# A change to a kernel

A Trainium2 kernel in raw Bass. Each change is traced through the code before it is run; then its result is given, and at the end why.

## The inputs

The reference program's inputs, by name, type and shape:

~~~text
x: float32 [6250, 256]
src: int32 [100000]
dst: int32 [100000]
edge_attr_8: float32 [100000, 8]
edge_type_8: int32 [100000]
L0_gnn_Wq: float32 [256, 256]
L0_gnn_Wk: float32 [256, 256]
L0_gnn_Wv: float32 [256, 256]
L0_gnn_Wo: float32 [256, 256]
L0_ffn_W1: float32 [256, 1024]
L0_ffn_b1: float32 [1024]
L0_ffn_Wg: float32 [1024, 8]
L0_ffn_bg: float32 [8]
L0_ffn_Wd: float32 [8, 1024, 256]
L0_ffn_bd: float32 [8, 256]
L1_gnn_W: float32 [8, 256, 256]
L1_gnn_attn_src: float32 [8, 32]
L1_gnn_attn_dst: float32 [8, 32]
L1_ffn_router_w: float32 [8, 256]
L1_ffn_w1: float32 [8, 256, 256]
L1_ffn_b1: float32 [8, 256]
L1_ffn_w2: float32 [8, 256, 256]
L1_ffn_b2: float32 [8, 256]
~~~

## The kernel

This version passes the check below. Parts that the changes do not touch are left out, as marked.

~~~python
from contextlib import ExitStack
import concourse.bass as bass
from concourse import mybir
ALU = mybir.AluOpType
ACT = mybir.ActivationFunctionType
AX = mybir.AxisListType
F32 = mybir.dt.float32
BF16 = mybir.dt.bfloat16
I32 = mybir.dt.int32
U32 = mybir.dt.uint32
P = 128
N, FEAT, HEADS = 6250, 256, 8
DH = FEAT // HEADS
E = 100000
RELS = 8
# ... lines 16 to 24 left out
IT = 16
PAIRS = IT // 2
# ... lines 27 to 39 left out
TOP = 2
# ... lines 41 to 43 left out
QSCALE = float(DH) ** 0.5
LN_EPS = 1e-5
NUMC = FEAT + HEADS
# ... lines 47 to 66 left out
def constants(nc, m):
    with ExitStack() as ctx:
# ... lines 69 to 74 left out
        def _(pool):
# ... lines 76 to 80 left out
            pool.iota(hm[:, :], pattern=[[128, 2], [-DH, 8]], base=0, channel_multiplier=1).then_inc(s["raw"], 1)
# ... lines 82 to 85 left out
        def _(dve):
# ... lines 87 to 90 left out
            dve.tensor_copy(m.ident_b[:, :], m.ident[:, :])
# ... lines 92 to 94 left out
            link(dve.tensor_scalar(hf[:, :], hf[:, :], DH - 0.5, None, ALU.is_lt))
            link(dve.tensor_tensor(m.hmask[:, :], m.hmask[:, :], hf[:, :], ALU.mult))
def shared(nc, ctx, m):
# ... lines 98 to 101 left out
    m.ident_b = sb("ident_b", [P, P], BF16)
# ... lines 103 to 115 left out
def need(eng, sem, value):
    if not isinstance(value, int) or value > 0:
        eng.wait_ge(sem, value)
# ... lines 119 to 130 left out
def attention_layer(nc, m, d):
# ... lines 132 to 134 left out
    RING = 3
# ... lines 136 to 138 left out
    SUMS = 2
    ROW = 2 * FEAT + HEADS
    assert BANKS == RING and PAIRS % BANKS == 2
    with ExitStack() as ctx:
        s = sems(nc, m, "attn", "staged far masks turned turned_sb q_rows product reduced st_turned biased scan rows row_sums rows_l "
                 "cols most neg exp w_turned w_copied rows_f fac_in fac_out fac_less factor rescaled rescale weighted moved sums added "
# ... lines 145 to 148 left out
        KV = sb("KV", [P, RING * IT, ROW], F32)
        stage = sb("stage", [P, RING * IT], I32)
        OHB = sb("OHB", [P, IT, P], BF16)
        far = sb("far", [P, 4, P], F32)
        OHT = sb("OHT", [P, IT, P], F32)
# ... lines 154 to 159 left out
        bias = sb("bias", [P, RING, P], F32)
        lw = sb("lw", [1, RING, HEADS * IT + 1], F32)
        lb = sb("lb", [1, RING, HEADS, IT], F32)
        carry = sb("carry", [1, HEADS, IT], F32)
        ahead = sb("ahead", [1, HEADS * IT], F32)
        back = sb("back", [1, HEADS * IT + 1], F32)
        fac = sb("fac", [1, 4, HEADS], F32)
        FAC = sb("FAC", [P, HEADS], F32)
        TP = [ctx.enter_context(nc.psum_tensor(f"attn_TP{i}", [P, 1024], BF16)) for i in range(2)]
        QP = [ctx.enter_context(nc.psum_tensor(f"attn_QP{i}", [P, 2 * FEAT], F32)) for i in range(BANKS)]
        CH = ctx.enter_context(nc.psum_tensor("attn_CH", [P, 512], F32))
        SP = [ctx.enter_context(nc.psum_tensor(f"attn_SP{i}", [P, 512], F32)) for i in range(SUMS)]
        T, W = CH[:, 0:P], CH[:, P:2 * P]
        row_f, row_l = CH[0:1, 2 * P:3 * P], CH[0:1, 3 * P:4 * P]
        col_f, col_l, pfac = CH[:, P:P + 1], CH[:, P + 1:P + 2], CH[:, 2 * P:2 * P + HEADS]
        query = lambda blk: m.node[:, bass.ds(blk * NUMC + NUMC, FEAT)]
        def blocks_of(g, engine):
            return nc.values_load_multi_w_load_instructions(m.block_of[0:1, bass.ds(g * PAIRS, PAIRS)], engines=[engine], min_val=0,
                                                            max_val=LAST_BLOCK, skip_runtime_bounds_check_because="each is a pair's "
                                                            "block number")[1]
        with nc.Block() as block:
            @block.sync
            def _(sp):
                def body(k, i, turn):
                    if has(k, G):
                        need(sp, s["rows_f"], (k - RING + 1) * 3)
                        sp.dma_start(runs[:, i, :],
                                     d["runs"][bass.ds(k * IT, IT), :].unsqueeze(0).to_broadcast([HEADS, IT, 3 * P])).then_inc(runs_in[i], 16)
# ... lines 188 to 191 left out
                        every_head = lambda row: row[:, 0:IT - 1].unsqueeze(1).to_broadcast([1, HEADS, IT - 1])
# ... lines 193 to 199 left out
            def _(pool):
                def body(k, i, turn):
                    if has(k, G):
                        pool.wait_ge(s["staged"], k + 1)
                        for u in range(IT):
                            if u % 2 == 0:
                                need(pool, s["sums"], (k - RING) * PAIRS + (u // 2 + 1))
                            pool.indirect_dma_start(out=KV[:, i * IT + u, 0:2 * FEAT], out_offset=None, in_=d["kv_tab"][:, :],
# ... lines 208 to 211 left out
            def _(act):
                def restage(k, i):
                    if has(k, G):
                        act.copy(stage[:, i * IT:(i + 1) * IT], m.idx_src[:, bass.ds(k * IT, IT)]).then_inc(s["staged"], 1)
                def to_sbuf(k, q):
                    if has(k, G):
                        need(act, s["q_rows"], (k - 1) * PAIRS + (2 * q + 2))
                        act.wait_ge(s["turned"], k * QUADS + (q + 1))
                        act.copy(OHT[:, 4 * q:4 * q + 4, :].rearrange("p a b -> p (a b)"), TP[q % 2][:, 0:512]).then_inc(s["turned_sb"], 1)
                def move_masks(k, i, q):
                    if has(k, G):
                        act.wait_ge(s["reduced"], k * PAIRS + (2 * q + 2))
                        act.copy(KV[:, i * IT + 4 * q:i * IT + 4 * q + 4, 0:P], OHB[:, 4 * q:4 * q + 4, :]).then_inc(s["moved"], 1)
                def distances(k, q):
                    if has(k, G):
                        need(act, s["masks"], k * QUADS + q)
                        for n in range(4):
                            act.activation(far[:, n, :], m.iota_f[:, :], ACT.Abs, scale=-1.0,
                                           bias=m.dst_in[:, bass.ds(k * IT + 4 * q + n, 1)]).then_inc(s["far"], 1)
                def masks(k, q):
                    if has(k, G):
# ... lines 233 to 235 left out
                        act.activation(OHB[:, 4 * q:4 * q + 4, :], far[:, :, :], ACT.Relu, scale=-1.0, bias=1.0).then_inc(s["masks"], 1)
                def body(k, i, turn):
# ... lines 238 to 253 left out
                    if has(g, G):
# ... lines 255 to 259 left out
                        act.copy(KV[:, j * IT:(j + 1) * IT, 2 * FEAT:ROW], W.rearrange("p (h s) -> p s h", s=IT)).then_inc(s["w_copied"], 1)
# ... lines 261 to 264 left out
                    if has(g, G):
                        act.wait_ge(s["factor"], g + 1)
                        act.copy(FAC[:, :], pfac).then_inc(s["rescaled"], 1)
# ... lines 268 to 275 left out
                every_period(act, body, PERIODS)
            @block.tensor
            def _(pe):
                def turn_masks(k, q):
                    if has(k, G):
                        pe.wait_ge(s["masks"], k * QUADS + (q + 1))
                        need(pe, s["turned_sb"], k * QUADS + (q - 1))
                        for n in range(4):
                            mm = pe.transpose(TP[q % 2][:, n * P:(n + 1) * P], OHB[:, 4 * q + n, :], m.ident_b[:, :])
                        mm.then_inc(s["turned"], 1)
                def dst_rows(k, i, blks, v):
                    if has(k, G) and v < PAIRS:
                        pe.wait_ge(s["turned_sb"], k * QUADS + (v // 2 + 1))
                        need(pe, s["product"], k * PAIRS + (v + 1 - BANKS))
                        for u in (2 * v, 2 * v + 1):
                            mm = pe.matmul(QP[(2 * i + v) % BANKS][:, (u % 2) * FEAT:(u % 2 + 1) * FEAT], OHT[:, u, :], query(blks[v]),
                                           start=True, stop=True)
                        mm.then_inc(s["q_rows"], 1)
                def sum_pair(c, j, v):
                    if has(c, G):
                        pe.wait_ge(s["weighted"], c * PAIRS + (v + 1))
                        if v % 2 == 0:
                            pe.wait_ge(s["moved"], c * QUADS + (v // 2 + 1))
                        need(pe, s["added"], c * PAIRS + (v + 1 - SUMS))
                        for u in (2 * v, 2 * v + 1):
                            mm = pe.matmul(SP[v % SUMS][:, 0:NUMC], KV[:, j * IT + u, 0:P], KV[:, j * IT + u, FEAT:ROW],
                                           start=(u % 2 == 0), stop=(u % 2 == 1))
                        mm.then_inc(s["sums"], 1)
                def body(k, i, turn):
# ... lines 305 to 308 left out
                    if has(g, G):
                        pe.wait_ge(s["reduced"], (g + 1) * PAIRS)
                        need(pe, s["rescaled"], g)
                        pe.transpose(T, ST[:, :], m.ident[:, :]).then_inc(s["st_turned"], 1)
# ... lines 313 to 319 left out
                    if has(g, G):
                        pe.wait_ge(s["scan"], 2 * g + 2)
                        pe.transpose(row_f, A[:, 0:1], m.ident[:, :])
                        pe.transpose(row_l, A[:, P - 1:P], m.ident[:, :]).then_inc(s["rows"], 1)
# ... lines 324 to 332 left out
                    turn_masks(k + 1, 0)
                    dst_rows(k, i, to, 6)
                    sum_pair(c, n, 5)
                    dst_rows(k, i, to, 7)
                    sum_pair(c, n, 6)
                    if has(g, G):
                        pe.wait_ge(s["rows_f"], 3 * g + 3)
                        pe.wait_ge(s["exp"], g + 1)
                        pe.transpose(W, EX[:, :], m.ident[:, :]).then_inc(s["w_turned"], 1)
                    turn_masks(k + 1, 1)
                    sum_pair(c, n, 7)
                    if has(g, G):
                        pe.wait_ge(s["fac_less"], g + 1)
                        pe.wait_ge(s["w_copied"], g + 1)
                        pe.matmul(pfac, KV[0:1, j * IT, 0:P], fac[0:1, 3, :], start=True, stop=True).then_inc(s["factor"], 1)
                for q in range(2):
# ... lines 349 to 351 left out
            def _(dve):
                def product(k, i, turn, v):
                    if has(k, G):
                        if v % 2 == 0:
                            dve.wait_ge(kv_in[i][v // 2], (turn + 1) * (16 * 4))
                        dve.wait_ge(s["q_rows"], k * PAIRS + (v + 1))
                        keys = KV[:, i * IT + 2 * v:i * IT + 2 * v + 2, 0:FEAT]
                        dve.tensor_tensor(keys, keys, QP[(2 * i + v) % BANKS][:, :].rearrange("p (s c) -> p s c", c=FEAT),
                                          ALU.mult).then_inc(s["product"], 1)
                def sum_heads(k, i, v):
                    if has(k, G):
                        dve.wait_ge(s["product"], k * PAIRS + (v + 1))
                        if v == 0:
                            need(dve, s["st_turned"], k)
                        dve.tensor_reduce(ST[:, :].rearrange("p (h s) -> p s h", s=IT)[:, 2 * v:2 * v + 2, :],
                                          KV[:, i * IT + 2 * v:i * IT + 2 * v + 2, 0:FEAT].rearrange("p s (a b) -> p s a b", b=DH),
                                          AX.X, ALU.add).then_inc(s["reduced"], 1)
                def weigh(c, j, v):
                    if has(c, G) and v < PAIRS:
                        at = j * IT + 2 * v
                        rows = KV[:, at:at + 2, FEAT:2 * FEAT].rearrange("p s (a b) -> p s a b", b=DH)
                        dve.tensor_tensor(rows, rows, KV[:, at:at + 2, 2 * FEAT:ROW].unsqueeze(3).to_broadcast([P, 2, HEADS, DH]),
                                          ALU.mult).then_inc(s["weighted"], 1)
                def rescale(c, blks):
                    if has(c, G):
                        dve.wait_ge(s["rescaled"], c + 1)
                        need(dve, s["added"], c * PAIRS)
                        acc = m.node[:, bass.ds(blks[0] * NUMC, FEAT)].rearrange("p (h c) -> p h c", c=DH)
                        dve.scalar_tensor_tensor(acc, FAC[:, :].unsqueeze(2).to_broadcast([P, HEADS, DH]), 1.0, acc, ALU.add, ALU.mult
                                                 ).then_inc(s["rescale"], 1)
                        den = m.node[:, bass.ds(blks[0] * NUMC + FEAT, HEADS)]
                        dve.scalar_tensor_tensor(den, FAC[:, :], 1.0, den, ALU.add, ALU.mult).then_inc(s["rescale"], 1)
                def add(c, blks, v):
                    if has(c, G):
                        dve.wait_ge(s["sums"], c * PAIRS + (v + 1))
                        if v == 0:
                            dve.wait_ge(s["rescale"], 2 * c + 2)
                        else:
                            dve.wait_ge(s["added"], c * PAIRS + v)
                        acc = m.node[:, bass.ds(blks[v] * NUMC, NUMC)]
                        dve.scalar_tensor_tensor(acc, acc, m.same[:, bass.ds(c * IT + 2 * v, 1)], SP[v % SUMS][:, 0:NUMC],
                                                 ALU.mult, ALU.add).then_inc(s["added"], 1)
                def add_bias(g, j, turn):
                    if has(g, G):
                        dve.wait_ge(runs_in[j], landed(turn, j != 2) * (16 * 5))
                        dve.wait_ge(s["st_turned"], g + 1)
                        dve.tensor_tensor(TB[:, :], T, bias[:, j, :], ALU.add).then_inc(s["biased"], 1)
# ... lines 399 to 406 left out
                def chain_rows(g, j):
                    if has(g, G):
                        dve.wait_ge(s["rows"], g + 1)
# ... lines 410 to 437 left out
                dve.memset(m.node[:, 0:NUMC], 0.0)
                dve.memset(m.node[:, :].rearrange("p (b c) -> p b c", c=NUMC)[:, 1:, FEAT:], 0.0)
# ... lines 440 to 444 left out
                def body(k, i, turn):
# ... lines 446 to 448 left out
                    for v in range(PAIRS):
# ... lines 450 to 463 left out
                        if v < PAIRS - LEAD:
# ... lines 465 to 474 left out
                dve.wait_ge(s["added"], G * PAIRS)
                dve.memset(m.node[:, (LAST_BLOCK + 1) * NUMC:], 0.0)
# ... lines 477 to 500 left out
def norm_front(nc, m, ctx, name, tiles, banks=2, rows=2):
# ... lines 502 to 504 left out
    f.Y = sb("Y", [P, rows, FEAT], F32)
    f.row = (lambda t, i: i) if rows == 2 else (lambda t, i: t % rows)
# ... lines 507 to 510 left out
    T = [ctx.enter_context(nc.psum_tensor(f"{name}_T{i}", [P, 512], F32)) for i in range(banks)]
    f.T = [T[i * (banks - 1)][:, (2 - banks) * i * FEAT:(2 - banks) * i * FEAT + FEAT] for i in range(2)]
# ... lines 513 to 528 left out
def front_turn(pe, m, f, t, i):
    if has(t, f.tiles):
        pe.wait_ge(f.s["normed"], t + 1)
        need(pe, f.s["yT"], t + 1 - f.banks)
        for k in range(2):
            mm = pe.transpose(f.T[i][:, k * P:(k + 1) * P], f.Y[:, f.row(t, i), k * P:(k + 1) * P], m.ident[:, :])
        mm.then_inc(f.s["turned"], 1)
def front_copy(eng, copy, f, t, i, used, per=1):
    if has(t, f.tiles):
        eng.wait_ge(f.s["turned"], t + 1)
        need(eng, used, (t - 1) * per)
        copy(f.YT[:, i, :], f.T[i][:, 0:FEAT]).then_inc(f.s["yT"], 1)
def project_with_tables(nc, m, d):
    with ExitStack() as ctx:
        s = sems(nc, m, "qkv", "w mm q_out kv_out kv_free stored0 stored1")
        p = sems(nc, m, "prep", "last iota link ends ends_sb less bsel rows jt_turned jt jf jb dst src typ attr sent cleared "
                 "steps ids block_of rawf turned turned_sb ne tail scaled pl links mixed masked local out")
# ... lines 546 to 549 left out
        W = sb("W", [P, 2, 3 * FEAT], F32)
        X = sb("X", [P, 2, FEAT], F32)
        KV = sb("KV", [P, 2, 2 * FEAT], F32)
# ... lines 553 to 555 left out
        FULL = SGROUPS - 1
# ... lines 557 to 593 left out
        with nc.Block() as block:
            @block.sync
            def _(sp):
                def tables(t):
                    if t == -5:
                        for k in range(2):
                            sp.dma_start(W[:, k, :], d["wqkv"][k * P:(k + 1) * P, :]).then_inc(s["w"], 16)
# ... lines 601 to 604 left out
                    if t == 9:
# ... lines 606 to 609 left out
                        sp.dma_start(jb[:, :], steps[0:SPAD].rearrange("(o s) -> o s", o=1).to_broadcast([P, SPAD])).then_inc(p["jb"], 16)
# ... lines 611 to 625 left out
                    if t == 15:
                        at = FULL * P * P
                        sp.dma_start(ids[0:left, FULL, 0:P], flat[at:at + left * P].rearrange("(p n) -> p n", n=P)).then_inc(p["ids"], 16)
# ... lines 629 to 649 left out
                def body(t, i):
# ... lines 651 to 654 left out
                    if has(t, BLOCKS):
                        sp.wait_ge(s["kv_out"], t + 1)
                        sp.dma_start(d["kv_tab"][bass.ds(t * P, P), :], KV[:, i, :]).then_inc(stored[i], 16)
# ... lines 658 to 670 left out
            def _(pool):
# ... lines 672 to 674 left out
                def tables(t):
                    if t == 3:
                        pool.wait_ge(p["rows"], 3)
# ... lines 678 to 693 left out
            def _(act):
                def body(t, i):
                    if has(t, BLOCKS):
                        act.wait_ge(s["mm"], t + 1)
                        need(act, s["kv_free"], t - 1)
                        act.copy(KV[:, i, :], KVP[i][:, :]).then_inc(s["kv_out"], 1)
# ... lines 700 to 703 left out
            def _(dve):
# ... lines 705 to 711 left out
                def from_psum(n, h, order):
                    dve.wait_ge(p["turned"], 2 * order + h + 1)
                    to, at = turned_halves(n, h)
                    dve.tensor_copy(to, at).then_inc(p["turned_sb"], 1)
                def tables(t):
                    if t == -4:
# ... lines 718 to 723 left out
                        dve.tensor_scalar(second_i[:, :], step_i[:, 0:1], 1, None, ALU.bitwise_and).then_inc(p["rows"], 1)
                        link(dve.tensor_scalar(wide_i[:, :], step_i[:, :], 1, None, ALU.arith_shift_right))
                        dve.tensor_copy(wide_f[:, :], wide_i[:, :]).then_inc(p["less"], 1)
                        dve.wait_ge(p["rows"], 1)
                        dve.tensor_copy(second[:, :], second_i[:, :]).then_inc(p["rows"], 1)
# ... lines 729 to 741 left out
                    if t == 2:
                        dve.wait_ge(p["less"], SGROUPS + 1)
                        dve.wait_ge(p["rows"], 2)
                        dve.tensor_scalar(tsel_i[:, :], tsel[:, :], 2.0, second[:, 0:1], ALU.mult, ALU.add).then_inc(p["rows"], 1)
# ... lines 746 to 766 left out
                    if t == 15:
                        dve.wait_ge(p["turned_sb"], 2)
# ... lines 769 to 800 left out
                    if t == 24:
                        dve.wait_ge(p["turned_sb"], 4)
# ... lines 803 to 812 left out
                    if 34 <= t < 34 + MASKS:
                        if t == 34:
                            dve.wait_ge(p["turned_sb"], 6)
                        n = SPAD // MASKS
                        at = (t - 34) * n
                        dve.tensor_tensor(relmask[:, at * RELS:(at + n) * RELS].rearrange("p (s r) -> p s r", r=RELS),
                                          turned["typ"][:, at:at + n].unsqueeze(2).to_broadcast([P, n, RELS]),
                                          m.iota_f[:, 0:RELS].unsqueeze(1).to_broadcast([P, n, RELS]), ALU.is_equal).then_inc(p["masked"], 1)
# ... lines 821 to 844 left out
            def _(pe):
# ... lines 846 to 850 left out
                def tables(t):
# ... lines 852 to 863 left out
                    if t == 19:
                        pe.wait_ge(p["turned_sb"], 1)
                        turn("src", 0, 1)
                    if t == 20:
                        pe.wait_ge(p["turned_sb"], 2)
                        turn("src", 1, 1)
                    if t == 24:
                        pe.wait_ge(p["turned_sb"], 3)
# ... lines 872 to 876 left out
                    if t == 32:
                        pe.wait_ge(p["turned_sb"], 4)
# ... lines 879 to 907 left out
def attend_and_route(nc, m, d):
    KC = HID // P
    with ExitStack() as ctx:
# ... lines 911 to 924 left out
        before = sb("before", [P, P], F32)
# ... lines 926 to 935 left out
        after = m.sd[:, 2 * HID:2 * HID + BLOCKS * EXPERTS]
# ... lines 937 to 968 left out
        with nc.Block() as block:
            @block.sync
            def _(sp):
                spare = d["y_sorted"][SPARE:SPARE + EXPERTS * P, :].rearrange("(n p) c -> p n c", p=P)
                def weights():
# ... lines 974 to 979 left out
                    sp.dma_start(bg[:, :], d["bg"][0:1, :].to_broadcast([P, EXPERTS])).then_inc(s["w"], 16)
                def later_weights():
                    sp.wait_ge(s["zeroed"], 1)
                    sp.dma_start(spare, zeros[:, :].unsqueeze(1).to_broadcast([P, EXPERTS, FEAT])).then_inc(s["spare"], 16)
# ... lines 984 to 1080 left out
            def _(dve):
                def share(t, k):
# ... lines 1083 to 1091 left out
                    at = n // 2 * 8 + 2 * k
                    if k == 0:
                        dve.wait_ge(s["powed"], n + w)
                        dve.tensor_reduce(inv[:, 0:w], ex, AX.X, ALU.add).then_inc(s["share"], 1)
                        dve.wait_ge(s["share"], at + 1)
                        dve.reciprocal(inv[:, 0:w], inv[:, 0:w]).then_inc(s["share"], 1)
                    if k == 1:
                        dve.wait_ge(s["share"], at)
                        dve.tensor_tensor(ex, ex, wide(inv[:, 0:w]), ALU.mult).then_inc(s["share"], 1)
                        dve.wait_ge(s["share"], at + 1)
                        dve.tensor_reduce(prob, ex, AX.X, ALU.max).then_inc(s["share"], 1)
                    if k == 2:
                        dve.wait_ge(s["share"], at)
                        need(dve, s["counted"], n // 2)
                        dve.tensor_tensor(chosen, ex, wide(prob), ALU.is_equal).then_inc(s["share"], 1)
                        dve.wait_ge(s["share"], at + 1)
                        dve.tensor_tensor(picked, chosen, each, ALU.mult).then_inc(s["share"], 1)
                    if k == 3:
                        dve.wait_ge(s["share"], at)
                        dve.tensor_reduce(top[:, 0:w], picked, AX.X, ALU.min).then_inc(s["share"], 1)
                        dve.wait_ge(s["share"], at + 1)
# ... lines 1113 to 1115 left out
                def place(t, k):
# ... lines 1117 to 1119 left out
                    at = n // 2 * 6 + 2 * k
                    half = lambda a, h: a[:, h * EXPERTS:(h + 1) * EXPERTS]
                    if k == 0:
# ... lines 1123 to 1125 left out
                        dve.wait_ge(s["place"], at + 1)
                        dve.tensor_tensor(spot[:, :], filled[:, :], within, ALU.add).then_inc(s["place"], 1)
                    if k == 1:
                        dve.wait_ge(s["place"], at)
                        dve.tensor_tensor(spot[:, :], spot[:, :], hot[:, :], ALU.mult).then_inc(s["place"], 1)
                        dve.tensor_tensor(half(filled, 0), half(filled, 1), half(total, 1), ALU.add).then_inc(s["place"], 1)
                    if k == 2:
                        dve.wait_ge(s["place"], at)
                        w = min(2, BLOCKS - n)
                        dve.tensor_reduce(spot_of[:, n:n + w], two(spot[:, 0:w * EXPERTS]), AX.X, ALU.add).then_inc(s["place"], 1)
                        dve.wait_ge(s["place"], at + 1)
# ... lines 1137 to 1179 left out
                def body(t, i):
# ... lines 1181 to 1220 left out
                    if has(n, BLOCKS):
                        dve.tensor_scalar(r[:, i, :], node(n, FEAT, NUMC), 1e-30, None, ALU.max).then_inc(s["clipped"], 1)
# ... lines 1223 to 1243 left out
def expert_of_sorted(nc, m, d):
    KC = HID // P
    with ExitStack() as ctx:
# ... lines 1247 to 1256 left out
        T = [ctx.enter_context(nc.psum_tensor(f"exp_T{i}", [P, 512], F32)) for i in range(2)]
# ... lines 1258 to 1260 left out
        with nc.Block() as block:
            @block.sync
            def _(sp):
                def base_of(n):
                    return sp.value_load(m.tile_base[0:1, bass.ds(n, 1)], min_val=0, max_val=SPARE + (EXPERTS - 1) * P)
                def body(t, i):
                    if isinstance(t, int) and t == 1 - LEAD:
                        sp.dma_start(bd[:, :], d["bd"][0:1, :].to_broadcast([P, EXPERTS * FEAT])).then_inc(s["bd"], 16)
                    n, j = t + 4, (i + 1) % 2
                    if has(n, SORTED):
                        need(sp, s["turned"], n - 1)
                        at = base_of(n)
                        hold(sp, m)
                        sp.dma_start(Y[:, i, :], d["y_sorted"][bass.ds(at, P), :]).then_inc(y_in[i], 16)
# ... lines 1275 to 1296 left out
            def _(pe):
                def body(t, i):
# ... lines 1299 to 1310 left out
                    if has(n, SORTED):
                        slot_wait(pe, y_in[i], n, 16)
                        need(pe, s["yT"], n - 1)
                        for k in range(2):
                            mm = pe.transpose(T[i][:, k * P:(k + 1) * P], Y[:, i, k * P:(k + 1) * P], m.ident[:, :])
# ... lines 1316 to 1318 left out
            def _(dve):
                def body(t, i):
# ... lines 1321 to 1329 left out
                    if has(n, SORTED):
                        dve.wait_ge(s["turned"], n + 1)
                        need(dve, s["hidden"], (n - 1) * 2)
                        dve.tensor_copy(YT[:, i, :], T[i][:, 0:FEAT]).then_inc(s["yT"], 1)
                pipeline(dve, body, LEAD, 2, SORTED)
def project_relations(nc, m, d):
    RH = RELS * HEADS
    with ExitStack() as ctx:
# ... lines 1338 to 1351 left out
        H = sb("H", [P, 2, RELS * NUMC], F32)
        HP = [ctx.enter_context(nc.psum_tensor(f"pr_H{i}", [P, 512], F32)) for i in range(4)]
        SP_ = [ctx.enter_context(nc.psum_tensor(f"pr_S{i}", [P, 512], F32)) for i in range(2)]
        h_rows = d["h_tab"].rearrange("(n r) c -> n (r c)", r=RELS)
        by_rel = lambda i: H[:, i, :].rearrange("p (r c) -> p r c", c=NUMC)
        node = lambda t: m.node[:, bass.ds(t * NUMC, FEAT)]
        LEAD = 7
        with nc.Block() as block:
# ... lines 1360 to 1397 left out
            def _(act):
                def body(t, i):
                    if has(t, BLOCKS):
                        need(act, s["rows_free"], t - 1)
                        for g in range(4):
                            act.wait_ge(s["mm"], t * 4 + (g + 1))
                            act.copy(by_rel(i)[:, 2 * g:2 * g + 2, 0:FEAT],
                                     HP[g][:, :].rearrange("p (r c) -> p r c", r=2)).then_inc(s["h_out"], 1)
                    front_copy(act, act.copy, f, t + 2, i, s["mm"], 4)
                pipeline(act, body, LEAD, 1, BLOCKS)
            @block.vector
            def _(dve):
                def copy_fold():
                    dve.wait_ge(s["fold"], 2)
                    for h in range(2):
                        for j in range(2):
                            at = RELS * FEAT + j * RH
                            dve.tensor_copy(m.WX[:, h, at:at + RH].rearrange("p (r h) -> p r h", h=HEADS),
# ... lines 1416 to 1422 left out
                def body(t, i):
# ... lines 1424 to 1442 left out
                    if has(t, BLOCKS):
                        dve.wait_ge(s["sc_mm"], t + 1)
                        need(dve, s["rows_free"], t - 1)
                        dve.tensor_copy(by_rel(i)[:, :, FEAT:NUMC],
# ... lines 1447 to 1482 left out
def relational_layer(nc, m, d):
    RH = RELS * HEADS
    NEG_SLOPE = 0.2
    FLOOR = 0.0
    G = ITS
    PERIODS = G + 2
    RING = 3
    QUADS = IT // 4
    SUMS = 5
    LEAD = 3
    with ExitStack() as ctx:
        s = sems(nc, m, "rel", "rel_of staged far masks near dst_masks q_rows q_used reduced scored sg_turned scan rows row_sums rows_l "
                 "cols most neg exp w_turned w_copied rows_f fac_in fac_out fac_less factor rescaled rescale weighted sums added cleared")
        v_in = [new_sem(nc, m, f"rel_v_in{i}") for i in range(RING)]
        runs_in = [new_sem(nc, m, f"rel_runs_in{i}") for i in range(RING)]
        rows_in = [new_sem(nc, m, f"rel_rows_in{i}") for i in range(2)]
        sb = lambda nm, sh, dt: ctx.enter_context(nc.sbuf_tensor(f"rel_{nm}", sh, dt))
        rel_of = sb("of", [P, SPAD * RELS], BF16)
        V = sb("V", [P, RING * IT, NUMC], F32)
# ... lines 1502 to 1504 left out
        OHT = sb("OHT", [P, 2, IT, P], F32)
# ... lines 1506 to 1515 left out
        carry = sb("carry", [1, HEADS, IT], F32)
        ahead = sb("ahead", [1, HEADS * IT], F32)
        back = sb("back", [1, HEADS * IT + 1], F32)
        fac = sb("fac", [1, 4, HEADS], F32)
        FAC = sb("FAC", [P, HEADS], F32)
        QP = [ctx.enter_context(nc.psum_tensor(f"rel_QP{i}", [P, 8 * RH], F32)) for i in range(2)]
        CH = ctx.enter_context(nc.psum_tensor("rel_CH", [P, 512], F32))
        SP = [ctx.enter_context(nc.psum_tensor(f"rel_SP{i}", [P, 512], F32)) for i in range(SUMS)]
        T, W = CH[:, 0:P], CH[:, P:2 * P]
        row_f, row_l = CH[0:1, 2 * P:3 * P], CH[0:1, 3 * P:4 * P]
        col_f, col_l, pfac = CH[:, P:P + 1], CH[:, P + 1:P + 2], CH[:, 2 * P:2 * P + HEADS]
        steps_heads = lambda a: a.rearrange("p (s h) -> p s h", h=HEADS)
        def blocks_of(g, engine):
            return nc.values_load_multi_w_load_instructions(m.block_of[0:1, bass.ds(g * PAIRS, PAIRS)], engines=[engine], min_val=0,
                                                            max_val=LAST_BLOCK, skip_runtime_bounds_check_because="each is a pair's "
                                                            "block number")[1]
        with nc.Block() as block:
            @block.sync
            def _(sp):
                def body(k, i, turn):
                    if has(k, G):
                        need(sp, s["rows_f"], (k - RING + 1) * 3)
                        sp.dma_start(runs[:, i, :],
                                     d["runs"][bass.ds(k * IT, IT), :].unsqueeze(0).to_broadcast([HEADS, IT, 3 * P])).then_inc(runs_in[i], 16)
                        line = lambda j: d["links"][j * SGROUPS:(j + 1) * SGROUPS, :].rearrange("k p -> (k p)")[
                            bass.ds(k * IT, IT)].rearrange("(o s) -> o s", o=1)
                        every_head = lambda row: row[:, 0:IT - 1].unsqueeze(1).to_broadcast([1, HEADS, IT - 1])
# ... lines 1543 to 1547 left out
                def dst_rows_in(k):
                    if has(k, G):
                        need(sp, s["q_rows"], (k - 1) * QUADS)
                        sp.dma_start(OHT[:, k % 2, :, :].rearrange("p a b -> p (a b)"),
                                     d["dst_rows"][k * IT:(k + 1) * IT, :].rearrange("s e -> (s e)").rearrange("(o n) -> o n", o=1)
                                     .to_broadcast([P, IT * P])).then_inc(rows_in[k % 2], 16)
# ... lines 1554 to 1558 left out
            def _(pool):
                def body(k, i, turn):
                    if has(k, G):
                        pool.wait_ge(s["staged"], k + 1)
                        for u in range(IT):
                            if u % 2 == 0:
                                need(pool, s["sums"], (k - RING) * IT + (u + 2))
                            pool.indirect_dma_start(out=V[:, i * IT + u, :], out_offset=None, in_=d["h_tab"][:, :],
# ... lines 1567 to 1570 left out
            def _(act):
                def restage(k, i):
                    if has(k, G):
                        act.copy(stage[:, i * IT:(i + 1) * IT], m.idx_rel[:, bass.ds(k * IT, IT)]).then_inc(s["staged"], 1)
                def near(k, q):
                    if has(k, G):
                        act.wait_ge(rows_in[k % 2], (k // 2 + 1) * 16)
                        act.activation(OHT[:, k % 2, 4 * q:4 * q + 4, :], OHT[:, k % 2, 4 * q:4 * q + 4, :], ACT.Abs, scale=-1.0,
                                       bias=m.row_no[:, 0:1]).then_inc(s["near"], 1)
                def dst_masks(k, q):
                    if has(k, G):
                        act.wait_ge(s["near"], k * QUADS + (q + 1))
                        act.activation(OHT[:, k % 2, 4 * q:4 * q + 4, :], OHT[:, k % 2, 4 * q:4 * q + 4, :], ACT.Relu, scale=-1.0,
# ... lines 1584 to 1590 left out
                def masks(k, i, q):
                    if has(k, G):
                        need(act, s["sums"], (k - RING) * IT + (4 * q + 4))
                        act.wait_ge(s["far"], k * IT + (4 * q + 4))
                        at = i * IT + 4 * q
                        act.activation(OH[:, at:at + 4, :], far[:, :, :], ACT.Relu, scale=-1.0, bias=1.0).then_inc(s["masks"], 1)
                def body(k, i, turn):
# ... lines 1598 to 1613 left out
                    if has(g, G):
# ... lines 1615 to 1619 left out
                        act.copy(V[:, j * IT:(j + 1) * IT, FEAT:NUMC], W.rearrange("p (h s) -> p s h", s=IT)).then_inc(s["w_copied"], 1)
                    distances(k + 1, 1)
                    near(k + 1, 1)
                    if has(g, G):
                        act.wait_ge(s["factor"], g + 1)
                        act.copy(FAC[:, :], pfac).then_inc(s["rescaled"], 1)
# ... lines 1626 to 1636 left out
            def _(pe):
                def dst_rows(k, blks, q):
                    if has(k, G):
# ... lines 1640 to 1642 left out
                        for u in range(4 * q, 4 * q + 4):
                            mm = pe.matmul(QP[q // 2][:, (u % 8) * RH:(u % 8 + 1) * RH], OHT[:, k % 2, u, :],
                                           m.sd[:, bass.ds(blks[u // 2] * RH, RH)], start=True, stop=True)
                        mm.then_inc(s["q_rows"], 1)
                def sum_pair(c, j, v):
                    if has(c, G):
                        if v % 2 == 0:
                            pe.wait_ge(s["masks"], c * QUADS + (v // 2 + 1))
                        pe.wait_ge(s["weighted"], c * PAIRS + (v + 1))
                        for u in (2 * v, 2 * v + 1):
                            need(pe, s["added"], c * IT + (u + 1 - SUMS))
                            pe.matmul(SP[(c * IT + u) % SUMS][:, 0:NUMC], OH[:, j * IT + u, :], V[:, j * IT + u, :],
                                      start=True, stop=True).then_inc(s["sums"], 1)
                def body(k, i, turn):
# ... lines 1657 to 1659 left out
                    if has(g, G):
                        pe.wait_ge(s["scored"], g + 1)
                        need(pe, s["rescaled"], g)
                        pe.transpose(T, SG[:, :], m.ident[:, :]).then_inc(s["sg_turned"], 1)
# ... lines 1664 to 1667 left out
                    if has(g, G):
                        pe.wait_ge(s["scan"], 2 * g + 2)
                        pe.transpose(row_f, A[:, 0:1], m.ident[:, :])
                        pe.transpose(row_l, A[:, P - 1:P], m.ident[:, :]).then_inc(s["rows"], 1)
# ... lines 1672 to 1676 left out
                        pe.wait_ge(s["row_sums"], 2 * g + 2)
                        pe.transpose(col_f, ahead[0:1, :], m.ident[0:1, 0:1])
                        pe.transpose(col_l, back[0:1, 1:HEADS * IT + 1], m.ident[0:1, 0:1]).then_inc(s["cols"], 1)
                    dst_rows(k, blks, 3)
                    sum_pair(c, n, 5)
                    if has(g, G):
                        pe.wait_ge(s["rows_f"], 3 * g + 3)
                        pe.wait_ge(s["exp"], g + 1)
                        pe.transpose(W, EX[:, :], m.ident[:, :]).then_inc(s["w_turned"], 1)
                    sum_pair(c, n, 6)
                    if has(g, G):
                        pe.wait_ge(s["fac_less"], g + 1)
                        pe.wait_ge(s["masks"], g * QUADS + 1)
                        pe.wait_ge(s["w_copied"], g + 1)
                        pe.matmul(pfac, OH[0:1, j * IT, :], fac[0:1, 3, :], start=True, stop=True).then_inc(s["factor"], 1)
                    sum_pair(c, n, 7)
                every_period(pe, body, PERIODS)
            @block.vector
            def _(dve):
                def dst_products(k, h):
                    if has(k, G):
# ... lines 1698 to 1700 left out
                        dve.tensor_tensor(prod[:, :].rearrange("p (a h r) -> p a h r", h=HEADS, r=RELS),
                                          QP[h][:, :].rearrange("p (a h r) -> p a h r", h=HEADS, r=RELS),
                                          rel.unsqueeze(2).to_broadcast([P, 8, HEADS, RELS]), ALU.mult).then_inc(s["q_used"], 1)
# ... lines 1704 to 1708 left out
                def add(c, blks, u):
                    if has(c, G):
                        dve.wait_ge(s["sums"], c * IT + (u + 1))
                        need(dve, s["added"], c * IT + u)
                        acc = m.node[:, bass.ds(blks[u // 2] * NUMC, NUMC)]
                        dve.tensor_tensor(acc, acc, SP[(c * IT + u) % SUMS][:, 0:NUMC], ALU.add).then_inc(s["added"], 1)
                def weigh(c, j, v):
                    if has(c, G) and v < PAIRS:
                        at = j * IT + 2 * v
                        rows = V[:, at:at + 2, 0:FEAT].rearrange("p s (a b) -> p s a b", b=DH)
                        dve.tensor_tensor(rows, rows, V[:, at:at + 2, FEAT:NUMC].unsqueeze(3).to_broadcast([P, 2, HEADS, DH]),
                                          ALU.mult).then_inc(s["weighted"], 1)
                def rescale(c, blks):
                    if has(c, G):
                        dve.wait_ge(s["rescaled"], c + 1)
                        need(dve, s["added"], c * IT)
                        first = blks[0] * NUMC
                        acc = m.node[:, bass.ds(first, FEAT)].rearrange("p (h c) -> p h c", c=DH)
                        dve.scalar_tensor_tensor(acc, FAC[:, :].unsqueeze(2).to_broadcast([P, HEADS, DH]), 1.0, acc, ALU.add, ALU.mult
# ... lines 1728 to 1730 left out
                def score(g, j, turn):
                    if has(g, G):
                        dve.wait_ge(v_in[j], landed(turn, j != 2) * (16 * IT))
                        dve.wait_ge(s["reduced"], 2 * g + 2)
                        dve.tensor_tensor(steps_heads(S1[:, :]), steps_heads(ST[:, :]), V[:, j * IT:(j + 1) * IT, FEAT:NUMC],
# ... lines 1736 to 1739 left out
                def scan_rows(g, j, turn):
                    if has(g, G):
                        dve.wait_ge(runs_in[j], landed(turn, j != 2) * (16 * 4))
                        dve.wait_ge(s["sg_turned"], g + 1)
                        dve.tensor_tensor_scan(A[:, :], runs[:, j, 0:P], T, -BIG, ALU.add, ALU.max).then_inc(s["scan"], 1)
                        dve.wait_ge(s["scan"], 2 * g + 1)
                        dve.tensor_tensor_scan(A[:, ::-1], runs[:, j, P:0:-1], A[:, ::-1], -BIG, ALU.add, ALU.max).then_inc(s["scan"], 1)
                def chain_rows(g, j):
                    if has(g, G):
                        dve.wait_ge(s["rows"], g + 1)
# ... lines 1750 to 1755 left out
                def maxima(g, j):
                    if has(g, G):
# ... lines 1758 to 1768 left out
                        dve.scalar_tensor_tensor(B[:, :], B[:, :], FLOOR, T, ALU.max, ALU.subtract).then_inc(s["neg"], 1)
# ... lines 1770 to 1784 left out
                def body(k, i, turn):
# ... lines 1786 to 1790 left out
                    for v in range(PAIRS):
                        if v == 4:
                            maxima(g, j)
                        if v == PAIRS - 1 and has(g, G):
# ... lines 1795 to 1807 left out
                        if v == PAIRS - 1:
# ... lines 1809 to 1818 left out
def route_top2(nc, m, d):
# ... lines 1820 to 1823 left out
    ROUTED, SCATTER = 19, 16
    with ExitStack() as ctx:
        s = sems(nc, m, "route", "den inverse scaled x3 stats mv eps rstd shift normed rows based turned yT logits "
                 "choice counted slotted tables tok zeroed spare weights pad ones filled rest table_step")
# ... lines 1828 to 1830 left out
        ps = lambda nm: ctx.enter_context(nc.psum_tensor(f"route_{nm}", [P, 512], F32))
# ... lines 1832 to 1841 left out
        before = sb("before", [P, P], F32)
# ... lines 1843 to 1849 left out
        both = sb("both", [P, CHUNK + 1, EXPERTS], F32)
# ... lines 1851 to 1867 left out
        T = [ps(f"T{i}") for i in range(2)]
        LG = [ps(f"LG{i}") for i in range(2)]
        CNT = ps("CNT")
        node = lambda b: m.node[:, b * NUMC:b * NUMC + FEAT]
        heads = lambda a: a.rearrange("p (h c) -> p h c", c=DH)
# ... lines 1873 to 1875 left out
        with nc.Block() as block:
            @block.sync
            def _(sp):
# ... lines 1879 to 1881 left out
                for b in range(BLOCKS):
                    load(b)
                    if b == 3:
                        for k in range(2):
                            sp.dma_start(Wr[:, k, :], d["router"][k * P:(k + 1) * P, :]).then_inc(s["weights"], 16)
# ... lines 1887 to 1895 left out
                    if b == 32:
                        sp.dma_start(m.c2[:, :], d["mb2"][0:1, :].to_broadcast([P, EXPERTS * FEAT])).then_inc(s["spare"], 16)
# ... lines 1898 to 1904 left out
            def _(pool):
# ... lines 1906 to 1913 left out
                def scatter(b):
                    u = b // OUTS2
                    pool.wait_ge(s["slotted"], b // CHUNK + 1)
                    pool.wait_ge(s["rows"], 3 * (b + 1))
# ... lines 1918 to 1939 left out
            def _(act):
                def copy_turned(b):
                    if has(b, BLOCKS):
                        act.wait_ge(s["turned"], b + 1)
                        need(act, s["logits"], b - 1)
                        act.copy(YT[:, b % 2, :], T[b % 2][:, 0:FEAT]).then_inc(s["yT"], 1)
                act.wait_ge(s["zeroed"], 3)
                for b in range(BLOCKS):
# ... lines 1948 to 1952 left out
                    act.activation(Y2[:, row, 0, 0:FEAT], node(b), ACT.Identity, bias=shift[:, j, i:i + 1],
                                   scale=rstd[:, j, i:i + 1]).then_inc(s["rows"], 1)
                    act.activation(Y2[:, row, 1, 0:FEAT], node(b), ACT.Identity, bias=shift[:, j, i:i + 1],
                                   scale=rstd[:, j, i:i + 1]).then_inc(s["rows"], 1)
                    act.copy(Y2[:, row, :, FEAT:FEAT + 1], tok[:, b, :].unsqueeze(2)).then_inc(s["rows"], 1)
                    act.wait_ge(s["rows"], 3 * b + 2)
# ... lines 1959 to 1965 left out
            def _(pe):
# ... lines 1967 to 1986 left out
                pe.wait_ge(s["weights"], 32)
                pe.wait_ge(s["ones"], 2)
                for b in range(BLOCKS + COUNT + CHUNK):
                    if has(b, BLOCKS):
                        pe.wait_ge(s["rows"], 3 * b + 1)
# ... lines 1992 to 2002 left out
            def _(dve):
                def route(c, k):
                    if not has(c, CHUNKS2):
                        return
                    n, at = size(c), c * ROUTED + k
# ... lines 2008 to 2060 left out
                    if k == 18:
                        step(dve.tensor_copy(slot[:, :, c * CHUNK:c * CHUNK + n], spot[:, :, w]))
                        dve.wait_ge(s["choice"], at + 1)
# ... lines 2064 to 2092 left out
                dve.tensor_scalar(inv[:, :, :], every[:, :, FEAT:NUMC], 1e-12, None, ALU.add).then_inc(s["den"], 1)
# ... lines 2094 to 2145 left out
def experts_of_pairs(nc, m, d):
# ... lines 2147 to 2149 left out
    with ExitStack() as ctx:
# ... lines 2151 to 2154 left out
        ps = lambda nm: ctx.enter_context(nc.psum_tensor(f"pair_{nm}", [P, 512], F32))
# ... lines 2156 to 2164 left out
        both = sb("both", [P, BLOCKS], F32)
        T = [ps(f"T{i}") for i in range(2)]
        HB = [ps(f"HB{i}") for i in range(2)]
        RB = [ps(f"RB{i}") for i in range(2)]
        with nc.Block() as block:
# ... lines 2170 to 2206 left out
            def _(pe):
# ... lines 2208 to 2216 left out
                for t in range(SORTED2 + 1):
                    if has(t, SORTED2):
# ... lines 2219 to 2221 left out
                        for c in range(KB):
                            for k in range(KB):
                                at = k * FEAT + c * P
# ... lines 2225 to 2239 left out
            def _(dve):
# ... lines 2241 to 2249 left out
                def copy_turned(t):
                    if has(t, SORTED2):
# ... lines 2252 to 2257 left out
                        dve.tensor_copy(YT[:, t % 2, :], T[t % 2][:, 0:FEAT]).then_inc(s["yT"], 1)
# ... lines 2259 to 2282 left out
def mix_top2(nc, m, d):
    YR = 8
    with ExitStack() as ctx:
# ... lines 2286 to 2289 left out
        rows = d["y_out"].rearrange("(n k) c -> n (k c)", k=TOP)
        with nc.Block() as block:
            @block.sync
            def _(sp):
                for b in range(BLOCKS):
                    need(sp, s["mixed"], TOP * (b - YR + 1))
                    sp.dma_start(Y[:, b % YR, :], rows[b * P:(b + 1) * P, :]).then_inc(y_in[b % YR], 16)
# ... lines 2297 to 2401 left out
def kernel(**inputs):
# ... lines 2403 to 2406 left out
    def rows(a, n, fill=0):
# ... lines 2408 to 2430 left out
~~~

## The check

Each version is built for the chip and then run in the instruction-level simulator with its race detector on. The run must end, and the outputs must be finite and agree with the reference within bounds. A version can fail by a data race, a semaphore race, a deadlock, NaN or inf, wrong values, a read of memory that it has not written, or a refusal by the build. The simulator fills memory that was never written with NaN and refuses most reads of bytes that still belong to an earlier tile.

## Change 1, to the kernel above

~~~diff
--- before.py
+++ after.py
@@ -165,11 +165,13 @@
         back = sb("back", [1, HEADS * IT + 1], F32)
         fac = sb("fac", [1, 4, HEADS], F32)
         FAC = sb("FAC", [P, HEADS], F32)
-        TP = [ctx.enter_context(nc.psum_tensor(f"attn_TP{i}", [P, 1024], BF16)) for i in range(2)]
+        TP = ctx.enter_context(nc.psum_tensor("attn_TP", [P, 2, 512], BF16))
         QP = [ctx.enter_context(nc.psum_tensor(f"attn_QP{i}", [P, 2 * FEAT], F32)) for i in range(BANKS)]
         CH = ctx.enter_context(nc.psum_tensor("attn_CH", [P, 512], F32))
         SP = [ctx.enter_context(nc.psum_tensor(f"attn_SP{i}", [P, 512], F32)) for i in range(SUMS)]
-        T, W = CH[:, 0:P], CH[:, P:2 * P]
+        WB = ctx.enter_context(nc.psum_tensor("attn_WB", [P, 512], F32))
+        T, W = CH[:, 0:P], WB[:, 0:P]
+        weights = W.rearrange("p (h s) -> p s h", s=IT)
         row_f, row_l = CH[0:1, 2 * P:3 * P], CH[0:1, 3 * P:4 * P]
         col_f, col_l, pfac = CH[:, P:P + 1], CH[:, P + 1:P + 2], CH[:, 2 * P:2 * P + HEADS]
         query = lambda blk: m.node[:, bass.ds(blk * NUMC + NUMC, FEAT)]
@@ -217,7 +219,7 @@
                     if has(k, G):
                         need(act, s["q_rows"], (k - 1) * PAIRS + (2 * q + 2))
                         act.wait_ge(s["turned"], k * QUADS + (q + 1))
-                        act.copy(OHT[:, 4 * q:4 * q + 4, :].rearrange("p a b -> p (a b)"), TP[q % 2][:, 0:512]).then_inc(s["turned_sb"], 1)
+                        act.copy(OHT[:, 4 * q:4 * q + 4, :].rearrange("p a b -> p (a b)"), TP[:, q % 2, :]).then_inc(s["turned_sb"], 1)
                 def move_masks(k, i, q):
                     if has(k, G):
                         act.wait_ge(s["reduced"], k * PAIRS + (2 * q + 2))
@@ -281,7 +283,7 @@
                         pe.wait_ge(s["masks"], k * QUADS + (q + 1))
                         need(pe, s["turned_sb"], k * QUADS + (q - 1))
                         for n in range(4):
-                            mm = pe.transpose(TP[q % 2][:, n * P:(n + 1) * P], OHB[:, 4 * q + n, :], m.ident_b[:, :])
+                            mm = pe.transpose(TP[:, q % 2, n * P:(n + 1) * P], OHB[:, 4 * q + n, :], m.ident_b[:, :])
                         mm.then_inc(s["turned"], 1)
                 def dst_rows(k, i, blks, v):
                     if has(k, G) and v < PAIRS:
@@ -338,6 +340,7 @@
                     if has(g, G):
                         pe.wait_ge(s["rows_f"], 3 * g + 3)
                         pe.wait_ge(s["exp"], g + 1)
+                        need(pe, s["weighted"], g * PAIRS)
                         pe.transpose(W, EX[:, :], m.ident[:, :]).then_inc(s["w_turned"], 1)
                     turn_masks(k + 1, 1)
                     sum_pair(c, n, 7)
@@ -370,7 +373,7 @@
                     if has(c, G) and v < PAIRS:
                         at = j * IT + 2 * v
                         rows = KV[:, at:at + 2, FEAT:2 * FEAT].rearrange("p s (a b) -> p s a b", b=DH)
-                        dve.tensor_tensor(rows, rows, KV[:, at:at + 2, 2 * FEAT:ROW].unsqueeze(3).to_broadcast([P, 2, HEADS, DH]),
+                        dve.tensor_tensor(rows, rows, weights[:, 2 * v:2 * v + 2, :].unsqueeze(3).to_broadcast([P, 2, HEADS, DH]),
                                           ALU.mult).then_inc(s["weighted"], 1)
                 def rescale(c, blks):
                     if has(c, G):
~~~

### Trace

1. The diff, in order.
 - Allocation: `TP` goes from two tensors `[P, 1024]` BF16 to one `[P, 2, 512]` BF16. A new PSUM tensor `WB` of `[P, 512]` F32 appears. `W` moves from `CH[:, P:2 * P]` to `WB[:, 0:P]`, and `weights` is a view of `W`.
 - `to_sbuf` on ScalarE reads `TP[:, q % 2, :]`.
 - `turn_masks` on TensorE writes `TP[:, q % 2, n * P:(n + 1) * P]`.
 - Before the W transpose, TensorE gains `need(pe, s["weighted"], g * PAIRS)`.
 - `weigh` on VectorE takes its second operand from `weights[:, 2 * v:2 * v + 2, :]` in PSUM instead of from `KV[..., 2 * FEAT:ROW]`.

2. PSUM capacity. `assert BANKS == RING` with `RING = 3` gives 3 banks of QP. Before: 2 (TP) + 3 + 1 (CH) + 2 (SP) = 8. After: TP is 2 x 512 x 2 B = 2048 B = 1 bank, then 3 + 1 + 2 + 1 (WB) = 8. Each of the others is 2048 B. The total fits the 8 banks exactly.

3. Shapes and indices of TP. Slot 0 is bytes 0 to 1023 and slot 1 is bytes 1024 to 2047. The four transposes write 128 BF16 columns each: 4 x 128 = 512, one slot. The copy reads `[P, 512]` into an OHT view of `[P, 512]`. No slot overlaps the other in bytes, and each read names bytes that its transposes wrote. The BF16 transpose clears the bank's written-bits, but nothing accumulates in TP, so that effect is harmless.

4. Operand rules of `weigh`. `rows` is in SBUF and `weights` in PSUM: one tensor input from PSUM, which VectorE allows. W is `(h s)` with s = 16; the view gives `[P, 16, 8]`, the slice `[P, 2, 8]`, the broadcast `[P, 2, 8, 32]`, matching `rows`. The values equal the former KV copy, since `act.copy` moved the same F32 numbers with the same `p s h` order. This closes.

5. Lifetime of W. Is the next transpose able to overwrite weights still in use? For g = 0 the added need has value 0 and emits nothing; no earlier user exists. For g = 1 it asks weighted >= 8, all eight `weigh` of group 0. For g = 5 it asks 40, groups 0 to 4; the last group asks (G - 1) * 8. The writer is thus held behind every VectorE read of the former weights. The start of `weigh` relative to `w_copied` lies in omitted lines, but the unchanged kernel read ScalarE's copy in KV and so had to wait for it. That same wait puts the transpose and ScalarE's read of WB before VectorE's read.

6. Could the added wait close a cycle? It stands after `sum_pair(c, n, 6)`, which already asks weighted >= 8c + 7. The added value is one further if c is g - 1, and `sum_pair(c, n, 7)` asks the same value a few lines later. `weigh` has no wait of its own. A cycle would need `weigh(c, n, 7)` behind something on VectorE that needs the new W or the transposes of `turn_masks(k + 1, 1)`, which the wait now holds too. The VectorE body is omitted; the printed `v < PAIRS` guard in `weigh` fits calls made ahead of `add`, and nothing printed shows a cycle.

7. CH after the move. `col_f` and `col_l` still lie at CH columns 128 and 129, and `pfac` at 256 to 263. Taking W away only removes traffic from that bank. The pfac matmul keeps `w_copied` and `fac_less`; T still keeps `rescaled`. Closed.

8. The merged TP bank. Can TensorE write one slot while ScalarE reads the other? The writer's lines are `pe.wait_ge(s["masks"], k * QUADS + (q + 1))` and `need(pe, s["turned_sb"], k * QUADS + (q - 1))`. The reader is `to_sbuf`, waiting `turned >= k * QUADS + (q + 1)`.
 - k = 0, q = 0: the writer asks masks >= 1; turned becomes 1, releasing copy 0.
 - k = 0, q = 1: the writer asks masks >= 2 and turned_sb >= 0, which emits no wait. Copy 0 may be reading slot 0 while slot 1 is written.
 - k = 0, q = 2: turned_sb >= 1 says copy 0 is done; copy 1 may still be running.
 - k = 5, q = 1: turned_sb >= 20 is the copy of (4, 3); copy (5, 0) would need 21.
 - Last group, q = 3: the wait is 4(G - 1) + 2; the copy of q = 2 would make it 4(G - 1) + 3.
 The need always covers the copy two quads back. That sufficed with two banks. The Trainium skill's PSUM page states that TensorE and ScalarE on one bank and quadrant at once collide even at disjoint columns, so byte disjointness does not help.

9. Does another line order the neighbouring copy? Between `turn_masks(k + 1, 0)` and `turn_masks(k + 1, 1)` TensorE runs `dst_rows(k, i, to, 6)` and 7, both asking turned_sb >= 4k + 4, copy (k, 3). Copy (k + 1, 0) makes 4k + 5, so they do not cover it. The waits on `rows_f`, `weighted` and `added` name no mask copy either; the wait on `exp` is for a ScalarE instruction, and whether that one follows copy (k + 1, 0) lies in omitted lines. At the `turn_masks(k + 1, 0)` shown, the explicit need is 4k + 3, and the first printed request for 4k + 4 comes one line later in `dst_rows(..., 6)`.

10. One remaining candidate is `masks`. If ScalarE issued `to_sbuf(k, q - 1)` before `masks(k, q)`, its strict FIFO could carry an order. ScalarE's body is omitted, so that cannot be settled. TensorE's closing `for q in range(2):` suggests that the first two quads are turned ahead of the loop, which would put masks 0 and 1 ready before copy 0 is finished, the usual order for a two-slot buffer. The printed protocol does not close the question.

11. Forecast. Capacity, shapes, operand placement and W's reuse hold. The riskiest access is the TensorE write of TP slot q % 2 beside ScalarE's read of the other slot in the same 2 KiB bank; its wait is one copy short from the first two quads on. A PSUM bank conflict is expected first. Only an unseen ScalarE order could save it.

Verdict before the run: it fails with a data race (chance of passing: 12 in 100).

### Result

The version failed with a data race.

~~~text
PsumBankConflict: PSUM bank conflict (core 0): Activation READ(attn_TP) and the earlier PE WRITE(attn_TP) both use PSUM bank 0, partitions 0-31, and nothing orders them: the earlier instruction is PE instruction #326 and engine Activation is only synchronized with PE instructions through #322.
Prior Instruction I-9546 :  PE Matmult out=[dt.bfloat16@attn_TP_set+896:[[1024, 128], [1, 128]]] in=[dt.bfloat16@ident_b_set:[[128, 128], [1, 128]], dt.bfloat16@attn_OHB_set+896:[[2048, 128], [1, 128]]] start_tensor_calc=True stop_tensor_calc=True is_transpose=True tile_size=(128, 128) tile_position=(0, 0)  update:S[attn_turned]++1
Current Instruction I-5776 : ACT TensorCopy wait:S[attn_turned]>=1 out=[dt.float32@attn_OHT_set:[[2048, 128], [1, 512]]] in=[dt.bfloat16@attn_TP_set:[[1024, 128], [1, 512]]]  update:S[attn_turned_sb]++1
~~~

## Trying a fix

Steps 8 and 9 found this fault. ScalarE's copy of slot 0 waits only `attn_turned` >= 1, covering PE through #322, while PE #326 writes slot 1, at `attn_TP_set+896`, in bank 0. The repair tried holds each quad's transposes until the preceding copy ends, without blocking `factor` behind that new wait.

~~~diff
--- before.py
+++ after.py
@@ -282,5 +282,5 @@
                     if has(k, G):
                         pe.wait_ge(s["masks"], k * QUADS + (q + 1))
-                        need(pe, s["turned_sb"], k * QUADS + (q - 1))
+                        need(pe, s["turned_sb"], k * QUADS + q)
                         for n in range(4):
                             mm = pe.transpose(TP[:, q % 2, n * P:(n + 1) * P], OHB[:, 4 * q + n, :], m.ident_b[:, :])
@@ -343,5 +343,4 @@
                         need(pe, s["weighted"], g * PAIRS)
                         pe.transpose(W, EX[:, :], m.ident[:, :]).then_inc(s["w_turned"], 1)
-                    turn_masks(k + 1, 1)
                     sum_pair(c, n, 7)
                     if has(g, G):
@@ -349,4 +348,5 @@
                         pe.wait_ge(s["w_copied"], g + 1)
                         pe.matmul(pfac, KV[0:1, j * IT, 0:P], fac[0:1, 3, :], start=True, stop=True).then_inc(s["factor"], 1)
+                    turn_masks(k + 1, 1)
                 for q in range(2):
                     turn_masks(0, q)
~~~

Quad q now waits for `k * QUADS + q` copies, so the shared bank has one user at a time. `turn_masks(k + 1, 1)` moves behind `factor`, in case ScalarE reaches copy (k + 1, 0) only after its `FAC` copy, which waits for `factor`; those ScalarE lines are left out. The new risk is a deadlock over quads 2 and 3, whose calls and copies lie in omitted lines. A hidden conflict on `WB` is less likely, so passing is favoured. Chance of passing: 73 in 100.

The patched version passed the check.

The pass confirms that holding each quad's transposes until the preceding copy ends cures the conflict; the patched version was not run on a chip. The overlap of a quad's transposes with the previous copy is given up; `TP` and `WB` stay as changed. Moving `turn_masks(k + 1, 1)` behind `factor` rests on a guess at left-out ScalarE lines, and no run tested it alone, so its need is not proven.

## Why change 1 failed

The Trainium skill's PSUM page gives the rule: two engines must not use one bank and quadrant at once, whatever the columns. Before the change each slot had its own 2048 B bank, so the wait had only to guard reuse.

A chip would be harmed if the accesses overlap in time: the page measured a TensorE write beside a ScalarE read raising `PSUM_COLLISION`, and colliding reads mostly return wrong data. This kernel on a chip: not run.

The trace in hindsight. The forecast was right, and steps 8 and 9 decided it. Step 10 rested on the omitted ScalarE body and a guess from `for q in range(2):`; the failure settles that doubt for the copy it names, which no hidden order covers. Steps 5 and 6 also leaned on left-out VectorE lines, which the failure did not settle. The patched version keeps `WB`, the direct read in `weigh` and the added `weighted` wait, and its pass showed no race or deadlock there.

To carry over. When two PSUM slots used by different engines are merged into one 2 KiB bank, check that the two engines' accesses to the same quadrants of that bank are ordered, one way or the other, whichever slot each one uses; a wait that only guards reuse of the same slot does not order a write of one slot against a read of the other.
